# A change to a kernel

A Trainium2 kernel in Tile for eight cores. Each change is traced through the code before it is run; then its result is given, and at the end why.

## The inputs

From the reference program:

~~~python
kernel_name = 'mk_hybrid_d1_jaxref_r8_85569f'
~~~

The reference program's inputs, by name, type and shape, before any split over the cores:

~~~text
L0_attn_a_hidden_states: bfloat16 [2, 1024, 512]
L0_attn_a_Wq: bfloat16 [512, 512]
L0_attn_a_Wc: bfloat16 [512, 64]
L0_attn_a_Wk: bfloat16 [64, 512]
L0_attn_a_Wv: bfloat16 [64, 512]
L0_attn_a_Wo: bfloat16 [512, 512]
L0_attn_b_w_attn: bfloat16 [512, 1536]
L0_attn_b_b_attn: bfloat16 [1536]
L0_attn_b_w_proj: bfloat16 [512, 512]
L0_attn_b_b_proj: bfloat16 [512]
L0_ffn_lora_A: bfloat16 [8, 16, 512]
L0_ffn_lora_B: bfloat16 [8, 512, 16]
L0_ffn_W: bfloat16 [512, 512]
L0_ffn_bias: bfloat16 [512]
L0_ffn_lora_weights: bfloat16 [8]
~~~

## The kernel

This version passes the check below.

~~~python
import math
import ml_dtypes
import numpy as np
import concourse.bass as bass
import concourse.tile as tile
from concourse import mybir
from concourse.libnrt import PhysicalAddress, get_dma_mask_from_physical, logical_to_physical_core_id
BF = mybir.dt.bfloat16
F32 = mybir.dt.float32
HF = mybir.dt.float16
ALU = mybir.AluOpType
ACTF = mybir.ActivationFunctionType
POOL = mybir.EngineType.Pool
NODE = 128
EPS = 1e-5
CHUNKS = [(0, 4), (4, 2), (6, 2)]
SHIFT_A = 60.0
SHIFT_B = 50.0
RATE = 1.0
AHEAD = 4
LAG = 2
def input_shard_spec():
    return {}
def _phys(lg, par):
    return logical_to_physical_core_id(lg, par, trn_type="TRN2")
def _engines(ps, dsts, per):
    taken, out = 0, []
    for pd in dsts:
        free = get_dma_mask_from_physical(ps, pd) & ~taken
        mine = [e for e in range(16) if free >> e & 1][:per]
        assert len(mine) == per, (ps, pd, hex(free))
        m = sum(1 << e for e in mine)
        taken |= m
        out.append(m)
    return out
def _bf(a):
    return np.asarray(a, np.float32).astype(ml_dtypes.bfloat16)
def _tables():
    pos = np.arange(1024, dtype=np.float32)
    inv = (1.0 / np.float32(10000.0) ** (np.arange(0, 16, 2, dtype=np.float32) / np.float32(16))).astype(np.float32)
    fr = inv[:, None] * pos[None, :]
    cos16 = np.cos(np.concatenate([fr, fr], 0)).astype(np.float32)
    sin16 = np.sin(np.concatenate([fr, fr], 0)).astype(np.float32)
    sin16[:8] *= -1.0
    cos = np.tile(cos16, (8, 1))
    sin = np.tile(sin16, (8, 1))
    base = np.float32(2 ** (-2 ** (-(math.log2(32) - 3))))
    slopes = (base ** np.arange(1, 33, dtype=np.float32)).astype(np.float32)
    s16 = slopes * np.float32(16)
    s1 = _bf(s16).astype(np.float32)
    s2 = _bf(s16 - s1).astype(np.float32)
    ph, pl = np.floor(pos / 32) * 32, pos % 32
    qrow = np.stack([np.ones_like(pos)] * 3 + [ph, pl, ph, pl, np.zeros_like(pos)])
    krow = np.zeros((4, 8, 8, 1024), np.float32)
    for g in range(4):
        for i in range(8):
            h = 8 * g + i
            t = (s1[h].astype(np.float64) + s2[h].astype(np.float64)) * pos
            for j in range(3):
                krow[g, j, i] = _bf(t).astype(np.float32)
                t = t - krow[g, j, i]
            krow[g, 3:5, i] = -s1[h]
            krow[g, 5:7, i] = -s2[h]
    hm = np.zeros((128, 8), np.float32)
    for h in range(8):
        hm[16 * h:16 * h + 16, h] = 1.0
    return cos.astype(np.float16), sin.astype(np.float16), _bf(qrow), _bf(krow), _bf(np.eye(128)), hm
class Kern:
    def __init__(self, tc, ins, outs):
        self.tc, self.nc, self.ins, self.out = tc, tc.nc, ins, outs[0]
        self.i = {k.replace("L0_", ""): v for k, v in ins.items()}
    def sb(self, shape, dt, name):
        return self.pool.tile(shape, dt, name=name)
    def ms(self, shape, dt):
        return self.psum.tile(shape, dt, name="ms", tag="ms", bufs=2)
    def load(self):
        nc, I = self.nc, self.i
        cos, sin, qrow, krow, ident, hm = _tables()
        t = {n: nc.inline_tensor(a, name="tb_" + n) for n, a in
             dict(cos=cos, sin=sin, qrow=qrow, krow=krow, ident=ident, hm=hm).items()}
        sb = self.sb
        S, A = nc.sync, nc.scalar
        self.xt = sb([128, 8, 512], BF, "xt")
        self.id_t = sb([128, 128], BF, "ident")
        self.hm = sb([128, 8], F32, "hm")
        self.wq = sb([128, 4, 128], BF, "wq")
        self.wqr = sb([128, 4, 8, 2, 8], BF, "wqr")
        self.wc = sb([128, 4, 128], BF, "wc")
        self.wk = sb([128, 128], BF, "wk")
        self.wkr = sb([128, 8, 2, 8], BF, "wkr")
        self.wv = sb([128, 128], BF, "wv")
        self.cos = sb([128, 1024], HF, "cos")
        self.sin = sb([128, 1024], HF, "sin")
        self.ident = self.id_t[:]
        for w in (self.wc, self.wk, self.wv):
            nc.vector.memset(w[:], 0.0)
        for grp in range(2):
            lo = 64 * (1 - grp)
            nc.gpsimd.memset(self.qb[lo:lo + 64, grp, :], 0.0)
            nc.gpsimd.memset(self.kzb[lo:lo + 64, 4 * grp:4 * grp + 4, :].rearrange("p a c -> p (a c)"), 0.0)
        A.dma_start(out=self.id_t[:], in_=t["ident"][:, :])
        A.dma_start(out=self.wc[:, :, 0:64], in_=I["attn_a_Wc"][:, :].rearrange("(k p) c -> p k c", p=128))
        A.dma_start(out=self.cos[:], in_=t["cos"][:, :])
        A.dma_start(out=self.sin[:], in_=t["sin"][:, :])
        A.dma_start(out=self.hm[:], in_=t["hm"][:, :])
        pid = S.partition_id()
        g, b = pid % 4, pid // 4
        xr = I["attn_a_hidden_states"][:, :, :].rearrange("b (t p) d -> p (b t) d", p=128)
        cols = bass.ds(g * 128, 128)
        for i in range(2):
            S.dma_start(out=self.xt[:, 2 * i:2 * i + 2, :], in_=xr[:, bass.ds(b * 8 + 2 * i, 2), :])
        S.dma_start(out=self.wk[0:64, :], in_=I["attn_a_Wk"][:, cols])
        S.dma_start(out=self.wq[:], in_=I["attn_a_Wq"][:, cols].rearrange("(k p) c -> p k c", p=128))
        S.dma_start(out=self.wv[0:64, :], in_=I["attn_a_Wv"][:, cols])
        for i in range(2, 4):
            S.dma_start(out=self.xt[:, 2 * i:2 * i + 2, :], in_=xr[:, bass.ds(b * 8 + 2 * i, 2), :])
        self.xo = sb([128, 2, 512], BF, "xo")
        self.wo = sb([128, 4, 512], BF, "wo")
        self.wp = sb([128, 4, 512], BF, "wp")
        self.w = sb([128, 4, 512], BF, "w")
        self.la = sb([128, 512], BF, "la")
        self.lb = sb([128, 4, 8, 16], BF, "lb")
        self.lw = sb([128, 1], BF, "lw")
        self.br = sb([128, 2, 512], BF, "br")
        self.wat = sb([128, 4, 3, 128], BF, "wat")
        self.bqk = sb([128, 2], BF, "bqk")
        self.bv = sb([128, 128], BF, "bv")
        S.dma_start(out=self.w[:], in_=I["ffn_W"][:, :].rearrange("(o p) d -> p o d", p=128))
        S.dma_start(out=self.la[:], in_=I["ffn_lora_A"][:, :, :].rearrange("n r d -> (n r) d"))
        for o in range(4):
            S.dma_start(out=self.lb[:, o], in_=I["ffn_lora_B"][:, 128 * o:128 * o + 128, :].rearrange("n p r -> p n r"))
        for n in range(8):
            S.dma_start(out=self.lw[16 * n:16 * n + 16, :],
                        in_=I["ffn_lora_weights"][n:n + 1].rearrange("(a b) -> a b", b=1).broadcast_to([16, 1]))
        for s in range(2):
            S.dma_start(out=self.xo[:, s:s + 1, :], in_=xr[:, bass.ds(b * 8 + 4 * s + g, 1), :])
        S.dma_start(out=self.wo[:], in_=I["attn_a_Wo"][:, :].rearrange("(k p) c -> p k c", p=128))
        S.dma_start(out=self.br[:, 0, :], in_=I["ffn_bias"][:].rearrange("(a d) -> a d", a=1).broadcast_to([128, 512]))
        S.dma_start(out=self.br[:, 1, :], in_=I["attn_b_b_proj"][:].rearrange("(a d) -> a d", a=1).broadcast_to([128, 512]))
        war = I["attn_b_w_attn"][:, :].rearrange("(k p) (s c) -> p k s c", p=128, s=3)
        for s in (1, 0, 2):
            S.dma_start(out=self.wat[:, :, s, :], in_=war[:, :, s, cols])
        ba = I["attn_b_b_attn"][:].rearrange("(s c o) -> s c o", s=3, o=1)
        for s in range(2):
            S.dma_start(out=self.bqk[:, s:s + 1], in_=ba[s, cols, :])
        S.dma_start(out=self.bv[:], in_=I["attn_b_b_attn"][:].rearrange("(s a c) -> s a c", s=3, a=1)[2, :, cols].broadcast_to([128, 128]))
        for grp in range(2):
            lo = 64 * (1 - grp)
            S.dma_start(out=self.qb[lo:lo + 8, grp, :], in_=t["qrow"][:, :])
            S.dma_start(out=self.kzb[lo:lo + 8, 4 * grp:4 * grp + 4, :],
                        in_=t["krow"][bass.ds(g, 1), :, 4 * grp:4 * grp + 4, :].rearrange("o p a c -> (o p) a c"))
        S.dma_start(out=self.wp[:], in_=I["attn_b_w_proj"][:, :].rearrange("(k p) c -> p k c", p=128))
    def clear(self):
        G = self.nc.gpsimd
        G.memset(self.va[:].rearrange("p a b c -> p (a b) c")[:, :, 16:17], 1.0)
        G.memset(self.vb[:].rearrange("p a b c -> p (a b) c")[:, :, 16:17], 1.0)
        for f in self.fin:
            G.memset(f[:].rearrange("p a b c -> p (a b c)"), 0.0)
    def transpose_out(self, xn, dst, eng, dt=BF):
        nc = self.nc
        ps = self.ms([128, 4, 128], dt)
        ident = self.ident if dt == BF else self.ident_h[:]
        for k in range(4):
            nc.tensor.transpose(ps[:, k, :], xn[:, 128 * k:128 * k + 128], ident)
        if eng == "act":
            nc.scalar.copy(out=dst, in_=ps[:])
        else:
            nc.vector.tensor_copy(out=dst, in_=ps[:])
    def ln_pre(self, h):
        nc = self.nc
        st = self.wk_pool.tile([128, 4, 6], F32, name="st", tag="st")
        mv = self.wk_pool.tile([128, 4, 2], F32, name="mv", tag="mv")
        rs = self.wk_pool.tile([128, 4], F32, name="rs", tag="rs")
        for half in range(2):
            for j in (2 * half, 2 * half + 1):
                nc.vector.bn_stats(out=st[:, j, :], in_=self.xt[:, 4 * h + j, :])
                nc.vector.bn_aggr(out=mv[:, j, :], in_=st[:, j, :])
            sl = slice(2 * half, 2 * half + 2)
            if h == 0:
                nc.scalar.activation(out=rs[:, sl], in_=mv[:, sl, 1], func=ACTF.Ln, bias=self.eps[:])
                nc.scalar.activation(out=rs[:, sl], in_=rs[:, sl], func=ACTF.Exp, scale=-0.5)
            else:
                nc.vector.tensor_scalar(out=rs[:, sl], in0=mv[:, sl, 1], scalar1=EPS, scalar2=None, op0=ALU.add)
                nc.gpsimd.tensor_tensor(out=rs[:, sl], in0=rs[:, sl], in1=self.mhalf[:].broadcast_to([128, 2]), op=ALU.pow)
        yield 2
        for j in range(4):
            xn = self.wk_pool.tile([128, 512], HF, name="xn", tag="xn")
            nc.vector.tensor_scalar(out=xn[:], in0=self.xt[:, 4 * h + j, :], scalar1=mv[:, j, 0:1], scalar2=rs[:, j:j + 1],
                                    op0=ALU.subtract, op1=ALU.mult)
            t = 4 * h + j
            self.transpose_out(xn, self.lnT[:, :, 128 * t:128 * t + 128], "act" if h == 0 else "dve", HF)
            yield 1
    def evac(self, out, in_, h):
        if h == 0:
            self.nc.scalar.copy(out=out, in_=in_)
        else:
            self.nc.vector.tensor_copy(out=out, in_=in_)
    def lat(self, h):
        nc = self.nc
        ps = self.ms([128, 512], F32)
        for k in range(4):
            nc.tensor.matmul(ps[:], lhsT=self.wc[:, k, :], rhs=self.lnT[:, k, 512 * h:512 * h + 512], start=k == 0, stop=k == 3)
            if k < 3:
                yield 0
        self.evac(self.latT[:, 512 * h:512 * h + 512], ps[:], h)
        yield 2
    def rope(self, get, dst, h):
        nc = self.nc
        sl = slice(512 * h, 512 * h + 512)
        t = []
        for v, tab in enumerate((self.cos, self.sin)):
            ps = self.ms([128, 512], F32)
            for _ in get(v, ps):
                yield 0
            x = self.wk_pool.tile([128, 512], F32, name=f"t{v}", tag=f"t{v}")
            nc.vector.tensor_tensor(out=x[:], in0=ps[:], in1=tab[:, sl], op=ALU.mult)
            t.append(x)
            yield 1
        nc.vector.tensor_tensor(out=dst, in0=t[0][:], in1=t[1][:], op=ALU.add)
    def q_a(self, h):
        nc = self.nc
        def get(v, ps):
            for k in range(4):
                w = self.wq[:, k, :] if v == 0 else self.wqr[:, k].rearrange("p a b c -> p (a b c)")
                nc.tensor.matmul(ps[:], lhsT=w, rhs=self.lnT[:, k, 512 * h:512 * h + 512], start=k == 0, stop=k == 3)
                if k < 3:
                    yield
        yield from self.rope(get, self.qa[:, 512 * h:512 * h + 512], h)
    def k_a(self, h):
        nc = self.nc
        def get(v, ps):
            w = self.wk[:] if v == 0 else self.wkr[:].rearrange("p a b c -> p (a b c)")
            nc.tensor.matmul(ps[:], lhsT=w, rhs=self.latT[:, 512 * h:512 * h + 512], start=True, stop=True)
            return ()
        kc = self.wk_pool.tile([128, 512], HF, name="kc", tag="kc", bufs=2)
        yield from self.rope(get, kc[:], h)
        self.kc_a[h] = kc
    def kz_a(self, h, hs):
        for i in hs:
            self.nc.vector.tensor_scalar(out=self.kza[:, i, 512 * h:512 * h + 512], in0=self.kc_a[h][:], scalar1=self.hm[:, i:i + 1],
                                         scalar2=None, op0=ALU.mult)
    def v_a(self, h):
        nc = self.nc
        ps = self.ms([128, 4, 128], F32)
        for j in range(4):
            t = 4 * h + j
            nc.tensor.matmul(ps[:, j, :], lhsT=self.latT[:, 128 * t:128 * t + 128], rhs=self.wv[:], start=True, stop=True)
        self.evac(self.va[:, 4 * h:4 * h + 4, :, 0:16], ps[:].rearrange("p t (h d) -> p t h d", h=8), h)
        yield 1
    def prep_early(self):
        nc = self.nc
        self.ident_h = self.sb([128, 128], HF, "identh")
        nc.scalar.copy(out=self.ident_h[:], in_=self.ident)
        for half in range(2):
            nc.gpsimd.tensor_copy(out=self.wkr[:, :, half, :],
                                  in_=self.wk[:].rearrange("p (h s d) -> p h s d", h=8, s=2)[:, :, 1 - half, :])
        for half in range(2):
            nc.gpsimd.tensor_copy(out=self.wqr[:, :, :, half, :],
                                  in_=self.wq[:].rearrange("p k (h s d) -> p k h s d", h=8, s=2)[:, :, :, 1 - half, :])
    def prep_lora(self):
        nc = self.nc
        self.lbT = self.sb([128, 512], BF, "lbT")
        self.weff = self.sb([128, 4, 512], BF, "weff")
        lw32 = self.sb([128, 1], F32, "lw32")
        nc.vector.tensor_scalar(out=lw32[:], in0=self.lw[:], scalar1=2.0, scalar2=None, op0=ALU.mult)
        ps = self.ms([128, 512], BF)
        for o in range(4):
            nc.tensor.transpose(ps[:, 128 * o:128 * o + 128], self.lb[:, o].rearrange("p n r -> p (n r)"), self.ident)
        nc.vector.tensor_scalar(out=self.lbT[:], in0=ps[:], scalar1=lw32[:], scalar2=None, op0=ALU.mult)
        self.bqk32 = self.sb([128, 2], F32, "bqk32")
        nc.vector.tensor_copy(out=self.bqk32[:], in_=self.bqk[:])
        yield 1
        for d in range(4):
            ps = self.ms([128, 512], F32)
            nc.tensor.matmul(ps[:], lhsT=self.la[:, 128 * d:128 * d + 128], rhs=self.lbT[:], start=True, stop=False, skip_group_check=True)
            yield 0
            for o in range(4):
                nc.tensor.matmul(ps[:, 128 * o:128 * o + 128], lhsT=self.w[:, o, 128 * d:128 * d + 128], rhs=self.ident,
                                 start=False, stop=o == 3, skip_group_check=True)
            nc.vector.tensor_copy(out=self.weff[:, d, :], in_=ps[:])
            yield 1
    def sc(self):
        return self.psum.tile([128, 2, 512], F32, name="sc", tag="sc", bufs=2)
    def units(self, ph):
        us = []
        for c, (t0, nt) in enumerate(CHUNKS):
            nh = 4 // nt
            nhg = 8 // nh
            last = 7 if ph == "a" else t0 + nt - 1
            order = [(hg, kt) for hg in range(nhg) for kt in range(last + 1)]
            if ph == "a" and c == 0:
                order = [(hg, kt) for half in range(2) for hg in range(nhg) for kt in range(4 * half, 4 * half + 4)]
            for hg, kt in order:
                us.append(dict(ph=ph, c=c, t0=t0, nt=nt, nh=nh, hg=hg, hs=range(hg * nh, hg * nh + nh), kt=kt,
                               qs=t0 if ph == "a" else max(t0, kt),
                               bank=(ph, c, hg // 4), off=68 * (hg % 4), first=kt == 0 and hg % 4 == 0, last=kt == last,
                               end=kt == last and hg == nhg - 1, begin=kt == 0 and hg == 0))
        return us
    def S(self, u):
        nc = self.nc
        sc = u["sc"] = self.psum.tile([128, 512], F32, name="sc", tag="sc", bufs=4)
        n = 128 * (u["t0"] + u["nt"] - u["qs"])
        u["n"], u["W"] = n, 128 * u["nt"]
        for i, h in enumerate(u["hs"]):
            o = sc[:, i * u["W"]:i * u["W"] + n]
            kt = slice(128 * u["kt"], 128 * u["kt"] + 128)
            q = slice(128 * u["qs"], 128 * u["qs"] + n)
            kz, qq = (self.kza, self.qa[:, q]) if u["ph"] == "a" else (self.kzb, self.qb[:, h // 4, q])
            nc.tensor.matmul(o, lhsT=kz[:, h, kt], rhs=qq, start=True, stop=True, skip_group_check=True)
    def E(self, u):
        nc = self.nc
        n, W, nh = u["n"], u["W"], u["nh"]
        p = u["p"] = self.wk_pool.tile([128, 512], BF, name="pt", tag="pt", bufs=8)
        src = u["sc"][:].rearrange("p (h w) -> p h w", w=W)[:, :, 0:n]
        dst = p[:].rearrange("p (h w) -> p h w", w=W)[:, :, 0:n]
        if u["ph"] == "a":
            nc.scalar.activation(out=dst, in_=src, func=ACTF.Exp, scale=0.25, bias=-SHIFT_A)
        else:
            nc.scalar.activation(out=dst, in_=src, func=ACTF.Exp, scale=1.0 / 16.0, bias=-SHIFT_B)
            if u["kt"] >= u["t0"]:
                d = dst[:, :, 0:128]
                nc.gpsimd.affine_select(out=d, in_=d, pattern=[[0, nh], [1, 128]], compare_op=ALU.is_ge, fill=self.zero,
                                        base=0, channel_multiplier=-1)
    def PV(self, u):
        nc = self.nc
        first = u["first"]
        if first:
            self.pvs[u["bank"]] = self.psum.tile([128, 512], F32, name="pv", tag="pv", bufs=2)
        pv = self.pvs[u["bank"]]
        v = self.va if u["ph"] == "a" else self.vb
        d = u["qs"] - u["t0"]
        for i, h in enumerate(u["hs"]):
            for j in range(d, u["nt"]):
                idx = u["off"] + 17 * (j * u["nh"] + i)
                nc.tensor.matmul(pv[:, idx:idx + 17],
                                 lhsT=u["p"][:, i * u["W"] + 128 * (j - d):i * u["W"] + 128 * (j - d) + 128],
                                 rhs=v[:, u["kt"], h, :], start=first, stop=u["last"], skip_group_check=True)
                first = False
        if u["last"]:
            self.norm(u)
        if u["end"]:
            self.att_out(u["ph"], u["c"])
    def norm(self, u):
        nc = self.nc
        nt, nh = u["nt"], u["nh"]
        c0 = (64 if u["ph"] == "b" else 0) + 8 * u["t0"] + u["hg"] * 4
        rc = self.rc[:, c0:c0 + 4]
        pv = self.pvs[u["bank"]][:, u["off"]:u["off"] + 68].rearrange("p (x e) -> p x e", e=17)
        nc.vector.reciprocal(out=rc, in_=pv[:, :, 16])
        dst = self.at[u["ph"]][:, u["t0"]:u["t0"] + nt, u["hg"] * nh:u["hg"] * nh + nh, :]
        nc.vector.tensor_tensor(out=dst, in0=pv[:, :, 0:16].rearrange("p (j h) d -> p j h d", h=nh),
                                in1=rc.rearrange("p (j h o) -> p j h o", h=nh, o=1).broadcast_to([128, nt, nh, 16]), op=ALU.mult)
    def att_out(self, ph, c):
        nc = self.nc
        t0, nt = CHUNKS[c]
        ps = self.ms([128, 4, 128], BF)
        for j in range(nt):
            nc.tensor.transpose(ps[:, j, :], self.at[ph][:, t0 + j].rearrange("p h d -> p (h d)"), self.ident)
        nc.vector.tensor_copy(out=self.atT[ph][:, t0:t0 + nt, :], in_=ps[:, 0:nt, :])
        self.send_tiles(ph, c)
    def arms(self):
        for arm in self.tc.SwitchCoreId([POOL], n=4 * NODE):
            r = arm.logical % 8
            base = (arm.logical - r) % NODE
            par = arm.node_id_4 & 1
            yield arm, r, [_phys(base + j, par) for j in range(8)]
    def tr(self, src, dst, pd, m, sem):
        pa = PhysicalAddress.from_phys(pd)
        return bass.RemoteDMATransfer(dma_engine_mask=m, src=src, dst=bass.Dst(dst, rid=pa.rid, pnc=pa.pnc, write_sem=sem.sem))
    def send_tiles(self, ph, c):
        t0, nt = CHUNKS[c]
        sem, recv = self.sem[ph][c], self.a2[ph][c]
        for arm, r, ps in self.arms():
            own = [ps[r // 4 * 4 + j] for j in range(4)]
            ms = _engines(arm.pa.phys, own, 4)
            self.cc.remote_dma_fused([self.tr(self.atT[ph][:, t0 + (j - t0) % nt, :], recv[:, r % 4, :], own[j], ms[j], sem)
                                      for j in range(4)])
    def recv_tiles(self, ph, c):
        self.cc.wait_inc(self.sem[ph][c], 16, acquire=[self.a2[ph][c][:]])
    def send_ln(self, c):
        t0, nt = CHUNKS[c]
        sem = self.sem["g"][c]
        for arm, r, ps in self.arms():
            if r % 4 in [(t0 + j) % 4 for j in range(nt)]:
                dst = [ps[r // 4 * 4 + j] for j in range(4)]
                ms = _engines(arm.pa.phys, dst, 4)
                t = 4 * (t0 // 4) + r % 4
                self.cc.remote_dma_fused([self.tr(self.l2o[c][:], self.l2[c][:, t - t0], dst[j], ms[j], sem) for j in range(4)])
    def recv_ln(self, c):
        self.cc.wait_inc(self.sem["g"][c], 4 * CHUNKS[c][1], acquire=[self.l2[c][:]])
    def send_out(self, c):
        t0, nt = CHUNKS[c]
        sem = self.sem["o"][c]
        recv = self.fin[c]
        for arm, r, ps in self.arms():
            if r % 4 in [(t0 + j) % 4 for j in range(nt)]:
                m = _engines(arm.pa.phys, [ps[0]], 8)
                j = r % 4 - t0 % 4
                self.cc.remote_dma_fused([self.tr(self.x4[c][:], recv[:, r // 4, j], ps[0], m[0], sem)])
            if r == 0:
                self.cc.wait_inc(sem, 2 * nt * 8, acquire=[recv[:]])
    def store(self, c):
        t0, nt = CHUNKS[c]
        for b in range(2):
            self.nc.sync.dma_start(out=self.out[b, 128 * t0:128 * (t0 + nt), :].rearrange("(t p) d -> p t d", p=128),
                                   in_=self.fin[c][:, b])
    def ln_tile(self, x, name):
        nc = self.nc
        st = self.wk_pool.tile([128, 6], F32, name="st1", tag="st1")
        mv = self.wk_pool.tile([128, 2], F32, name="mv1", tag="mv1")
        rs = self.wk_pool.tile([128, 1], F32, name="rs1", tag="rs1")
        nc.vector.bn_stats(out=st[:], in_=x[:])
        nc.vector.bn_aggr(out=mv[:], in_=st[:])
        nc.vector.tensor_scalar(out=mv[:, 1:2], in0=mv[:, 1:2], scalar1=EPS, scalar2=None, op0=ALU.add)
        nc.gpsimd.tensor_tensor(out=rs[:], in0=mv[:, 1:2], in1=self.mhalf[:], op=ALU.pow)
        xn = self.wk_pool.tile([128, 512], BF, name="xn1", tag="xn1")
        nc.vector.tensor_scalar(out=xn[:], in0=x[:], scalar1=mv[:, 0:1], scalar2=rs[:], op0=ALU.subtract, op1=ALU.mult)
        return xn
    def lin(self, lhs, w):
        nc = self.nc
        ps = self.ms([128, 512], F32)
        for k in range(4):
            nc.tensor.matmul(ps[:], lhsT=lhs(k), rhs=w[:, k, :], start=k == 0, stop=k == 3)
            if k < 3:
                yield 0
        return ps
    def padd(self, x, which, name):
        y = self.wk_pool.tile([128, 512], F32, name=name, tag=name, bufs=2)
        self.nc.vector.tensor_tensor(out=y[:], in0=x[:], in1=self.br[:, which, :], op=ALU.add)
        return y
    def ffn(self, xn, res, dst):
        nc = self.nc
        lT = self.wk_pool.tile([128, 4, 128], BF, name="lT", tag="lT")
        self.transpose_out(xn, lT[:], "dve")
        yield 1
        ps = yield from self.lin(lambda k: lT[:, k, :], self.weff)
        nc.vector.tensor_tensor(out=dst[:], in0=ps[:], in1=res[:], op=ALU.add)
    def mid(self, c):
        nc = self.nc
        slot = 0 if c == 0 else 1
        self.recv_tiles("a", c)
        ps = yield from self.lin(lambda k: self.a2["a"][c][:, k, :], self.wo)
        x1 = self.wk_pool.tile([128, 512], F32, name="x1", tag="x1", bufs=2)
        nc.vector.tensor_tensor(out=x1[:], in0=ps[:], in1=self.xo[:, slot, :], op=ALU.add)
        xn = self.ln_tile(x1, "m1")
        x1b = self.padd(x1, 0, "x1b")
        yield 5
        x2 = self.wk_pool.tile([128, 512], F32, name="x2", tag="x2", bufs=2)
        yield from self.ffn(xn, x1b, x2)
        xn = self.ln_tile(x2, "m2")
        self.nc.vector.tensor_tensor(out=self.x2[c][:], in0=x2[:], in1=self.br[:, 1, :], op=ALU.add)
        yield 5
        self.transpose_out(xn, self.l2o[c][:], "dve")
        self.send_ln(c)
        yield 8
        self.recv_ln(c)
        yield from self.qkv(c)
    def qkv(self, c):
        nc = self.nc
        t0, nt = CHUNKS[c]
        n = 128 * nt
        sl = slice(128 * t0, 128 * t0 + n)
        l2 = self.l2[c]
        for s in (1, 0):
            ps = self.ms([128, 512], F32)
            for k in range(4):
                nc.tensor.matmul(ps[:, 0:n], lhsT=self.wat[:, k, s, :], rhs=l2[:, :, k, :], start=k == 0, stop=k == 3)
                if k < 3 and (nt == 4 or k == 1):
                    yield 0
            if s == 0:
                for grp in range(2):
                    r = slice(64 * grp, 64 * grp + 64)
                    nc.vector.tensor_scalar(out=self.qb[r, grp, sl], in0=ps[r, 0:n], scalar1=self.bqk32[r, 0:1], scalar2=None, op0=ALU.add)
            else:
                kc = self.wk_pool.tile([128, 512], BF, name="kcb", tag="kcb", bufs=2)
                nc.vector.tensor_scalar(out=kc[:, 0:n], in0=ps[:, 0:n], scalar1=self.bqk32[:, 1:2], scalar2=None, op0=ALU.add)
                for i in range(8):
                    r = slice(64 * (i // 4), 64 * (i // 4) + 64)
                    nc.vector.tensor_scalar(out=self.kzb[r, i, sl], in0=kc[r, 0:n], scalar1=self.hm[r, i:i + 1],
                                            scalar2=None, op0=ALU.mult)
            yield 1
        ps = self.ms([128, 4, 128], F32)
        for j in range(nt):
            for k in range(4):
                nc.tensor.matmul(ps[:, j, :], lhsT=l2[:, j, k, :], rhs=self.wat[:, k, 2, :], start=k == 0, stop=k == 3)
            if j < nt - 1:
                yield 0
        nc.vector.tensor_tensor(out=self.vb[:, t0:t0 + nt, :, 0:16], in0=ps[:, 0:nt].rearrange("p t (h d) -> p t h d", h=8),
                                in1=self.bv[:].rearrange("p (o h d) -> p o h d", o=1, h=8).broadcast_to([128, nt, 8, 16]), op=ALU.add)
        yield 1
    def tail(self, c):
        nc = self.nc
        self.recv_tiles("b", c)
        ps = yield from self.lin(lambda k: self.a2["b"][c][:, k, :], self.wp)
        x3 = self.wk_pool.tile([128, 512], F32, name="x3", tag="x3", bufs=2)
        nc.vector.tensor_tensor(out=x3[:], in0=ps[:], in1=self.x2[c][:], op=ALU.add)
        xn = self.ln_tile(x3, "m3")
        x3b = self.padd(x3, 0, "x3b")
        yield 5
        yield from self.ffn(xn, x3b, self.x4[c])
        self.send_out(c)
        self.store(c)
        yield 1
    def run(self):
        tc, nc = self.tc, self.nc
        with (
            tc.sbuf_pool(name="sb", bufs=1) as self.pool,
            tc.sbuf_pool(name="wkp", bufs=2) as self.wk_pool,
            tc.tile_pool(name="ps", bufs=1, space=bass.MemoryType.PSUM) as self.psum,
        ):
            sb = self.sb
            self.eps = sb([128, 1], F32, "eps")
            self.mhalf = sb([128, 1], F32, "mhalf")
            self.pvs = {}
            self.zt = sb([128, 512], BF, "zt")
            nc.gpsimd.memset(self.zt[:], 0.0)
            self.rc = sb([128, 128], F32, "rc")
            self.lnT = sb([128, 4, 1024], HF, "lnT")
            self.latT = sb([128, 1024], HF, "latT")
            self.qa = sb([128, 1024], HF, "qa")
            self.kza = sb([128, 8, 1024], HF, "kza")
            self.va = sb([128, 8, 8, 17], BF, "va")
            self.vb = sb([128, 8, 8, 17], BF, "vb")
            self.qb = sb([128, 2, 1024], BF, "qb")
            self.kzb = sb([128, 8, 1024], BF, "kzb")
            self.kc_a = {}
            self.at = {p: sb([128, 8, 8, 16], BF, "at" + p) for p in "ab"}
            self.atT = {p: sb([128, 8, 128], BF, "atT" + p) for p in "ab"}
            self.a2 = {p: [sb([128, 4, 128], BF, f"a2{p}{c}") for c in range(3)] for p in "ab"}
            self.l2o = [sb([128, 4, 128], BF, f"l2o{c}") for c in range(3)]
            self.l2 = [sb([128, nt, 4, 128], BF, f"l2_{c}") for c, (_, nt) in enumerate(CHUNKS)]
            self.x2 = [sb([128, 512], F32, f"x2_{c}") for c in range(3)]
            self.x4 = [sb([128, 512], BF, f"x4_{c}") for c in range(3)]
            self.fin = [sb([128, 2, nt, 512], BF, f"fin{c}") for c, (_, nt) in enumerate(CHUNKS)]
            nc.vector.memset(self.eps[:], EPS)
            nc.vector.memset(self.mhalf[:], -0.5)
            nc.scalar.preload_act_table_set("natural_log_exp_and_others")
            self.load()
            self.prep_early()
            self.clear()
            self.zero = nc.gpsimd.to_reg(0.0)
            shared = [t[:] for p in "ab" for t in self.a2[p]] + [t[:] for t in self.l2] + [t[:] for t in self.fin]
            with tc.collective(replica_groups=[list(range(8))], shared_outs=shared, sems=12) as self.cc:
                s = self.cc.sems
                self.sem = {"a": s[0:3], "b": s[3:6], "g": s[6:9], "o": s[9:12]}
                with tc.manual_schedule(engines={mybir.EngineType.PE, mybir.EngineType.Activation, mybir.EngineType.DVE, POOL}):
                    self.body()
    def warm(self, n):
        ps = self.ms([128, 512], F32)
        for _ in range(n):
            self.nc.tensor.matmul(ps[:], lhsT=self.zt[:, 0:128], rhs=self.zt[:], start=True, stop=True)
    def body(self):
        def go(gen, n=0):
            for _ in gen:
                pass
        self.warm(16)
        g = self.ln_pre(0)
        next(g)
        for _ in range(4):
            next(g)
            self.warm(2)
        go(self.lat(0))
        self.warm(2)
        qg = self.q_a(0)
        while next(qg) == 0:
            pass
        go(self.k_a(0))
        self.kz_a(0, range(2))
        go(qg)
        go(self.v_a(0))
        def half1():
            self.kz_a(0, (2, 3))
            yield from self.ln_pre(1)
            self.kz_a(0, range(4, 8))
            yield from self.lat(1)
            yield from self.k_a(1)
            self.kz_a(1, range(2))
            yield from self.v_a(1)
            for i in range(2, 8, 2):
                self.kz_a(1, [i, i + 1])
                yield 1
            yield from self.q_a(1)
            yield from self.prep_lora()
        us = self.units("a") + self.units("b")
        N = len(us)
        end = {(u["ph"], u["c"]): k for k, u in enumerate(us) if u["end"]}
        starts = {0: [half1()]}
        mids = [self.mid(c) for c in range(3)]
        for c in range(3):
            starts.setdefault(end["a", c] + LAG + 5, []).append(mids[c])
        for c in range(2):
            starts.setdefault(end["b", c] + LAG + 6, []).append(self.tail(c))
        active = []
        hold = None
        credit = 0.0
        def step(item, k):
            nonlocal hold
            r = next(item[0], None)
            hold = item if r == 0 else None
            if r is None:
                active.remove(item)
            elif r > 1:
                item[1] = k + r
            return r is not None
        def finish(item, k):
            while item in active and step(item, k):
                pass
        for u in us[:AHEAD]:
            self.S(u)
        for k, u in enumerate(us):
            self.E(u)
            if k + AHEAD < N:
                nxt = us[k + AHEAD]
                if nxt["ph"] == "b" and nxt["begin"]:
                    while hold is not None and hold[0] is not mids[nxt["c"]]:
                        step(hold, k)
                    for it in [a for a in active if a[0] is mids[nxt["c"]]]:
                        finish(it, k)
                self.S(nxt)
            if k >= LAG:
                self.PV(us[k - LAG])
            active += [[g_, k] for g_ in starts.pop(k, [])]
            credit = min(credit + RATE * u["n"] * u["nh"] / 512, 2.0)
            while credit >= 1.0:
                item = hold or next((a for a in active if a[1] <= k), None)
                if item is None:
                    break
                step(item, k)
                credit -= 1.0
        for u in us[-LAG:]:
            self.PV(u)
        for it in list(active):
            finish(it, N)
        for _ in self.tail(2):
            pass
def kernel(tc, ins, outs):
    Kern(tc, ins, outs).run()
~~~

## The check

Each version is built for the chip and then run in the instruction-level simulator with its race detector on. The run must end, and the outputs must be finite and agree with the reference within bounds. A version can fail by a data race, a semaphore race, a deadlock, NaN or inf, wrong values, a read of memory that it has not written, or a refusal by the build. The simulator fills memory that was never written with NaN and refuses most reads of bytes that still belong to an earlier tile. Tile gives a tile its slot at its first write; tiles of one tag take their slots in the order in which the code first writes them, while other ready work may be reordered; a deadlock over slots is found when the kernel is built.

## Change 1, to the kernel above

~~~diff
--- before.py
+++ after.py
@@ -182,14 +182,17 @@
             else:
                 nc.vector.tensor_scalar(out=rs[:, sl], in0=mv[:, sl, 1], scalar1=EPS, scalar2=None, op0=ALU.add)
                 nc.gpsimd.tensor_tensor(out=rs[:, sl], in0=rs[:, sl], in1=self.mhalf[:].broadcast_to([128, 2]), op=ALU.pow)
-        yield 2
-        for j in range(4):
-            xn = self.wk_pool.tile([128, 512], HF, name="xn", tag="xn")
-            nc.vector.tensor_scalar(out=xn[:], in0=self.xt[:, 4 * h + j, :], scalar1=mv[:, j, 0:1], scalar2=rs[:, j:j + 1],
-                                    op0=ALU.subtract, op1=ALU.mult)
-            t = 4 * h + j
-            self.transpose_out(xn, self.lnT[:, :, 128 * t:128 * t + 128], "act" if h == 0 else "dve", HF)
-            yield 1
+            yield 1.6
+        xn = {}
+        for j in range(5):
+            if j < 4:
+                xn[j] = self.wk_pool.tile([128, 512], HF, name="xn", tag="xn", bufs=3)
+                nc.vector.tensor_scalar(out=xn[j][:], in0=self.xt[:, 4 * h + j, :], scalar1=mv[:, j, 0:1], scalar2=rs[:, j:j + 1],
+                                        op0=ALU.subtract, op1=ALU.mult)
+            if j > 0:
+                t = 4 * h + j - 1
+                self.transpose_out(xn[j - 1], self.lnT[:, :, 128 * t:128 * t + 128], "act" if h == 0 else "dve", HF)
+            yield 0.9
     def evac(self, out, in_, h):
         if h == 0:
             self.nc.scalar.copy(out=out, in_=in_)
@@ -203,7 +206,7 @@
             if k < 3:
                 yield 0
         self.evac(self.latT[:, 512 * h:512 * h + 512], ps[:], h)
-        yield 2
+        yield 1.0
     def rope(self, get, dst, h):
         nc = self.nc
         sl = slice(512 * h, 512 * h + 512)
@@ -215,7 +218,7 @@
             x = self.wk_pool.tile([128, 512], F32, name=f"t{v}", tag=f"t{v}")
             nc.vector.tensor_tensor(out=x[:], in0=ps[:], in1=tab[:, sl], op=ALU.mult)
             t.append(x)
-            yield 1
+            yield 0.3
         nc.vector.tensor_tensor(out=dst, in0=t[0][:], in1=t[1][:], op=ALU.add)
     def q_a(self, h):
         nc = self.nc
@@ -226,6 +229,7 @@
                 if k < 3:
                     yield
         yield from self.rope(get, self.qa[:, 512 * h:512 * h + 512], h)
+        self.done.add(("q", h))
     def k_a(self, h):
         nc = self.nc
         def get(v, ps):
@@ -237,6 +241,7 @@
         self.kc_a[h] = kc
     def kz_a(self, h, hs):
         for i in hs:
+            self.done.add(("k", h, i))
             self.nc.vector.tensor_scalar(out=self.kza[:, i, 512 * h:512 * h + 512], in0=self.kc_a[h][:], scalar1=self.hm[:, i:i + 1],
                                          scalar2=None, op0=ALU.mult)
     def v_a(self, h):
@@ -246,7 +251,8 @@
             t = 4 * h + j
             nc.tensor.matmul(ps[:, j, :], lhsT=self.latT[:, 128 * t:128 * t + 128], rhs=self.wv[:], start=True, stop=True)
         self.evac(self.va[:, 4 * h:4 * h + 4, :, 0:16], ps[:].rearrange("p t (h d) -> p t h d", h=8), h)
-        yield 1
+        self.done.add(("v", h))
+        yield 0.5
     def prep_early(self):
         nc = self.nc
         self.ident_h = self.sb([128, 128], HF, "identh")
@@ -269,7 +275,7 @@
         nc.vector.tensor_scalar(out=self.lbT[:], in0=ps[:], scalar1=lw32[:], scalar2=None, op0=ALU.mult)
         self.bqk32 = self.sb([128, 2], F32, "bqk32")
         nc.vector.tensor_copy(out=self.bqk32[:], in_=self.bqk[:])
-        yield 1
+        yield 1.2
         for d in range(4):
             ps = self.ms([128, 512], F32)
             nc.tensor.matmul(ps[:], lhsT=self.la[:, 128 * d:128 * d + 128], rhs=self.lbT[:], start=True, stop=False, skip_group_check=True)
@@ -278,7 +284,7 @@
                 nc.tensor.matmul(ps[:, 128 * o:128 * o + 128], lhsT=self.w[:, o, 128 * d:128 * d + 128], rhs=self.ident,
                                  start=False, stop=o == 3, skip_group_check=True)
             nc.vector.tensor_copy(out=self.weff[:, d, :], in_=ps[:])
-            yield 1
+            yield 0.5
     def sc(self):
         return self.psum.tile([128, 2, 512], F32, name="sc", tag="sc", bufs=2)
     def units(self, ph):
@@ -338,8 +344,6 @@
                 first = False
         if u["last"]:
             self.norm(u)
-        if u["end"]:
-            self.att_out(u["ph"], u["c"])
     def norm(self, u):
         nc = self.nc
         nt, nh = u["nt"], u["nh"]
@@ -352,12 +356,14 @@
                                 in1=rc.rearrange("p (j h o) -> p j h o", h=nh, o=1).broadcast_to([128, nt, nh, 16]), op=ALU.mult)
     def att_out(self, ph, c):
         nc = self.nc
+        yield 1.0
         t0, nt = CHUNKS[c]
         ps = self.ms([128, 4, 128], BF)
         for j in range(nt):
             nc.tensor.transpose(ps[:, j, :], self.at[ph][:, t0 + j].rearrange("p h d -> p (h d)"), self.ident)
         nc.vector.tensor_copy(out=self.atT[ph][:, t0:t0 + nt, :], in_=ps[:, 0:nt, :])
         self.send_tiles(ph, c)
+        yield 3.2
     def arms(self):
         for arm in self.tc.SwitchCoreId([POOL], n=4 * NODE):
             r = arm.logical % 8
@@ -404,7 +410,7 @@
         for b in range(2):
             self.nc.sync.dma_start(out=self.out[b, 128 * t0:128 * (t0 + nt), :].rearrange("(t p) d -> p t d", p=128),
                                    in_=self.fin[c][:, b])
-    def ln_tile(self, x, name):
+    def ln_tile(self, x):
         nc = self.nc
         st = self.wk_pool.tile([128, 6], F32, name="st1", tag="st1")
         mv = self.wk_pool.tile([128, 2], F32, name="mv1", tag="mv1")
@@ -413,6 +419,7 @@
         nc.vector.bn_aggr(out=mv[:], in_=st[:])
         nc.vector.tensor_scalar(out=mv[:, 1:2], in0=mv[:, 1:2], scalar1=EPS, scalar2=None, op0=ALU.add)
         nc.gpsimd.tensor_tensor(out=rs[:], in0=mv[:, 1:2], in1=self.mhalf[:], op=ALU.pow)
+        yield 2.2
         xn = self.wk_pool.tile([128, 512], BF, name="xn1", tag="xn1")
         nc.vector.tensor_scalar(out=xn[:], in0=x[:], scalar1=mv[:, 0:1], scalar2=rs[:], op0=ALU.subtract, op1=ALU.mult)
         return xn
@@ -432,27 +439,28 @@
         nc = self.nc
         lT = self.wk_pool.tile([128, 4, 128], BF, name="lT", tag="lT")
         self.transpose_out(xn, lT[:], "dve")
-        yield 1
+        yield 0.9
         ps = yield from self.lin(lambda k: lT[:, k, :], self.weff)
         nc.vector.tensor_tensor(out=dst[:], in0=ps[:], in1=res[:], op=ALU.add)
     def mid(self, c):
         nc = self.nc
         slot = 0 if c == 0 else 1
+        yield from self.att_out("a", c)
         self.recv_tiles("a", c)
         ps = yield from self.lin(lambda k: self.a2["a"][c][:, k, :], self.wo)
         x1 = self.wk_pool.tile([128, 512], F32, name="x1", tag="x1", bufs=2)
         nc.vector.tensor_tensor(out=x1[:], in0=ps[:], in1=self.xo[:, slot, :], op=ALU.add)
-        xn = self.ln_tile(x1, "m1")
+        xn = yield from self.ln_tile(x1)
         x1b = self.padd(x1, 0, "x1b")
-        yield 5
+        yield 0.8
         x2 = self.wk_pool.tile([128, 512], F32, name="x2", tag="x2", bufs=2)
         yield from self.ffn(xn, x1b, x2)
-        xn = self.ln_tile(x2, "m2")
+        xn = yield from self.ln_tile(x2)
         self.nc.vector.tensor_tensor(out=self.x2[c][:], in0=x2[:], in1=self.br[:, 1, :], op=ALU.add)
-        yield 5
+        yield 0.8
         self.transpose_out(xn, self.l2o[c][:], "dve")
         self.send_ln(c)
-        yield 8
+        yield 4.0
         self.recv_ln(c)
         yield from self.qkv(c)
     def qkv(self, c):
@@ -478,7 +486,7 @@
                     r = slice(64 * (i // 4), 64 * (i // 4) + 64)
                     nc.vector.tensor_scalar(out=self.kzb[r, i, sl], in0=kc[r, 0:n], scalar1=self.hm[r, i:i + 1],
                                             scalar2=None, op0=ALU.mult)
-            yield 1
+            yield 0.5
         ps = self.ms([128, 4, 128], F32)
         for j in range(nt):
             for k in range(4):
@@ -487,20 +495,21 @@
                 yield 0
         nc.vector.tensor_tensor(out=self.vb[:, t0:t0 + nt, :, 0:16], in0=ps[:, 0:nt].rearrange("p t (h d) -> p t h d", h=8),
                                 in1=self.bv[:].rearrange("p (o h d) -> p o h d", o=1, h=8).broadcast_to([128, nt, 8, 16]), op=ALU.add)
-        yield 1
+        yield 0.5
     def tail(self, c):
         nc = self.nc
+        yield from self.att_out("b", c)
         self.recv_tiles("b", c)
         ps = yield from self.lin(lambda k: self.a2["b"][c][:, k, :], self.wp)
         x3 = self.wk_pool.tile([128, 512], F32, name="x3", tag="x3", bufs=2)
         nc.vector.tensor_tensor(out=x3[:], in0=ps[:], in1=self.x2[c][:], op=ALU.add)
-        xn = self.ln_tile(x3, "m3")
+        xn = yield from self.ln_tile(x3)
         x3b = self.padd(x3, 0, "x3b")
-        yield 5
+        yield 0.8
         yield from self.ffn(xn, x3b, self.x4[c])
         self.send_out(c)
         self.store(c)
-        yield 1
+        yield 0.5
     def run(self):
         tc, nc = self.tc, self.nc
         with (
@@ -512,6 +521,7 @@
             self.eps = sb([128, 1], F32, "eps")
             self.mhalf = sb([128, 1], F32, "mhalf")
             self.pvs = {}
+            self.done = set()
             self.zt = sb([128, 512], BF, "zt")
             nc.gpsimd.memset(self.zt[:], 0.0)
             self.rc = sb([128, 128], F32, "rc")
@@ -556,8 +566,9 @@
         self.warm(16)
         g = self.ln_pre(0)
         next(g)
-        for _ in range(4):
-            next(g)
+        next(g)
+        next(g)
+        for _ in g:
             self.warm(2)
         go(self.lat(0))
         self.warm(2)
@@ -570,41 +581,54 @@
         go(self.v_a(0))
         def half1():
             self.kz_a(0, (2, 3))
-            yield from self.ln_pre(1)
-            self.kz_a(0, range(4, 8))
+            g = self.ln_pre(1)
+            yield next(g)
+            self.kz_a(0, (4, 5))
+            yield next(g)
+            self.kz_a(0, (6, 7))
+            yield from g
             yield from self.lat(1)
             yield from self.k_a(1)
             self.kz_a(1, range(2))
             yield from self.v_a(1)
             for i in range(2, 8, 2):
                 self.kz_a(1, [i, i + 1])
-                yield 1
+                yield 0.5
             yield from self.q_a(1)
             yield from self.prep_lora()
         us = self.units("a") + self.units("b")
         N = len(us)
         end = {(u["ph"], u["c"]): k for k, u in enumerate(us) if u["end"]}
-        starts = {0: [half1()]}
+        h1 = half1()
+        starts = {0: [h1]}
         mids = [self.mid(c) for c in range(3)]
         for c in range(3):
-            starts.setdefault(end["a", c] + LAG + 5, []).append(mids[c])
+            starts.setdefault(end["a", c] + LAG, []).append(mids[c])
         for c in range(2):
-            starts.setdefault(end["b", c] + LAG + 6, []).append(self.tail(c))
+            starts.setdefault(end["b", c] + LAG, []).append(self.tail(c))
         active = []
+        now = 0.0
         hold = None
         credit = 0.0
-        def step(item, k):
-            nonlocal hold
+        def step(item):
+            nonlocal hold, now
             r = next(item[0], None)
             hold = item if r == 0 else None
             if r is None:
                 active.remove(item)
-            elif r > 1:
-                item[1] = k + r
+            elif r > 0:
+                item[1] = now + r
             return r is not None
-        def finish(item, k):
-            while item in active and step(item, k):
+        def finish(item):
+            while item in active and step(item):
                 pass
+        def need(*keys):
+            for key in keys:
+                while key not in self.done:
+                    if hold is not None and hold[0] is not h1:
+                        step(hold)
+                    else:
+                        step(next(a for a in active if a[0] is h1))
         for u in us[:AHEAD]:
             self.S(u)
         for k, u in enumerate(us):
@@ -613,24 +637,32 @@
                 nxt = us[k + AHEAD]
                 if nxt["ph"] == "b" and nxt["begin"]:
                     while hold is not None and hold[0] is not mids[nxt["c"]]:
-                        step(hold, k)
+                        step(hold)
                     for it in [a for a in active if a[0] is mids[nxt["c"]]]:
-                        finish(it, k)
+                        finish(it)
+                if nxt["ph"] == "a":
+                    need(("q", nxt["c"] > 0), *[("k", nxt["kt"] // 4, h) for h in nxt["hs"]])
                 self.S(nxt)
             if k >= LAG:
+                if us[k - LAG]["ph"] == "a":
+                    need(("v", us[k - LAG]["kt"] // 4))
                 self.PV(us[k - LAG])
-            active += [[g_, k] for g_ in starts.pop(k, [])]
-            credit = min(credit + RATE * u["n"] * u["nh"] / 512, 2.0)
+            active += [[g_, now] for g_ in starts.pop(k, [])]
+            cols = u["n"] * u["nh"]
+            steps = 0
+            credit = min(credit + RATE * cols / 512, 1.99)
             while credit >= 1.0:
-                item = hold or next((a for a in active if a[1] <= k), None)
+                item = hold or next((a for a in active if a[1] <= now), None)
                 if item is None:
                     break
-                step(item, k)
+                step(item)
+                steps += 1
                 credit -= 1.0
+            now += max(cols * 0.000833 + 0.051, cols * 0.00071 + 0.27 * steps)
         for u in us[-LAG:]:
             self.PV(u)
         for it in list(active):
-            finish(it, N)
+            finish(it)
         for _ in self.tail(2):
             pass
 def kernel(tc, ins, outs):
~~~

### Trace

1. Hunks in order.
- `ln_pre`: a yield after each half. The normalise/transposes loop becomes a skewed `range(5)` with `xn` in a dict, tag "xn" at `bufs=3`.
- `lat`, `rope`, `v_a`, `prep_lora`, `kz` loop, `qkv`, `ffn`, `tail`: yields become fractional microseconds.
- `q_a`, `kz_a`, `v_a`: `self.done.add(...)`.
- `PV` no longer calls `att_out`. `att_out` becomes a generator (tag "ms", `at`, `atT`, `sem[ph][c]`) called at the head of `mid` and `tail`.
- `ln_tile`: generator, with a yield between the pow and the `xn1` write (tags mv1, rs1, xn1).
- `body`: `now` clock, `need`, earlier `starts`, changed prologue calls.

2. Prologue of `ln_pre(0)`. The new `yield 1.6` is indented inside `for half`. The first two `next(g)` issue statistics for j=0,1 and j=2,3. The third issues `xn[0]`. `for _ in g` then gives j=1..4, each ending in a transpose of `xn[j-1]` and `warm(2)`. At j=4 only `xn[3]` is transposed, to t=4h+3, so all four column blocks of `lnT` are written before `go(self.lat(0))`. At most two `xn` tiles are live against three slots.

3. Space. The pool "sb" adds to 149,984 bytes per partition: 106,304 declared in `run`, 38,240 in `load` and 5,440 in the two preps. The work pool with three `xn` slots adds about 48,640. The total of 198,624 is about 14 KiB under the about 208 KiB that the Trainium skill's SBUF page leaves. PSUM is unchanged: ms 2, sc 4, pv 2, eight banks.

4. Are the keys of `need` matched? The query is `("q", nxt["c"] > 0)`, a bool, while the set holds `("q", 0)` and `("q", 1)`. False equals 0 and hashes alike, so they match. Chunk 0 reads query columns 0..511 (half 0), chunks 1 and 2 read half 1. Keys `("k", kt//4, h)` match `("k", h, i)`. `kz_a` adds the key before the instruction, but both happen without a yield between, so `S` is traced after the write. `("v", h)` comes after the evacuation.

5. First trips of `need`. Initial `S` covers us[0..3], hg=0, kt 0..3: head 0 of `kza`, written by `kz_a(0, range(2))`; `go(qg)` has written `qa`. At k=0, nxt is us[4], head 1, present, so `need` does not look for h1 before it is active. At k=4 head 2 is needed; the first step of h1 at k=0 issued heads 2 and 3. At k=28, nxt=us[32], kt=4: `need(("k",1,0))` drives h1 through `lat(1)`, `k_a(1)`, `kz_a(1, range(2))`. At k=34 `need(("v",1))` precedes PV of us[32]. At k=60 `need(("q",1))` precedes us[64]. Can `next(a for a ...)` find nothing? Every key is added before h1 ends, so a missing key implies that h1 is still active.

6. `weff` before its read. After k=60 at the latest h1 is in `prep_lora`, beyond its first yield of 1.2. Full units take at least 0.478, so the wait is about three units, then four rounds of one zero step and a 0.5 wait: about unit 75. h1 stands first in `active`. mid 0 enters at k=65 and must wait 1.0+3.2+2.2+0.8+0.9 = 8.1, about 17 units, plus three zero steps of `lin`, before it evaluates `self.weff`: about unit 85. The attribute exists and all four blocks are written.

7. `att_out` reads. `end` is 63, 95, 127 for "a" and 159, 183, 215 for "b". Starts are end+2: 65, 97, 129, 161, 185. At such k, `PV(us[k-LAG])` runs `norm` on the last unit before `active +=`, so `at` is complete when the transposes are issued. `tail(2)` runs after the trailing PVs. Chunks use disjoint tile ranges of `at`, `atT` and `rc`, so an outstanding send does not meet a later write.

8. Do slots of tags mv1, rs1, xn1, lT, x1 run out, now that `ln_tile` is suspended with mv1 and rs1 live? These have two slots. A third live holder would wait for a reader later in the manual order, a deadlock. Gates: mid 0 is forced complete at k=124 (us[128]), mid 1 at k=156 (us[160]), mid 2 at k=180 (us[184]). mid 2 begins at 129, tail 0 at 161, tail 1 at 185. Pairs that can overlap are therefore mid0/mid1, mid1/mid2, mid2/tail0, tail0/tail1. With three waits and a few zero steps tail 0 needs some 25 to 35 units, and no third generator exists beside the last pair. Two holders fit two slots.

9. Could one generator cycle a tag twice while another holds one slot? Between the m1 and m2 calls of a mid lie at least 0.8, 0.9 and a `lin`, longer than the other's 2.2 window when priorities are close. Even otherwise only two tiles are live at once, and the slot is given at first write from what is free.

10. `ms`: two banks. Every tile that crosses a yield crosses only `yield 0`, and `hold` forces the same item next, in the credit loop and in `need` (`hold[0] is not h1` steps the holder; otherwise h1). The b gate drains a foreign hold first. `PV` no longer takes an ms tile while one is held. At the end, tail 1 from k=185 has about 30 units for roughly 9 microseconds of waits and 6 zero steps, so it is finished or nearly so; a leftover is finished in turn, and nobody else then holds a bank.

11. Semaphores. Send and wait stay in the same generator in that order: `send_tiles`, yield 3.2, `recv_tiles`, and `send_ln` before `recv_ln`. Each sem has one chunk and phase; counts 16, 4·nt and 2·nt·8 are untouched. All cores trace the same Pool order, each wait stands after its matching send call in the code, and the sends depend only on earlier program text, so no cross-core cycle forms. The arrivals write each arrival buffer once; `fin` is also cleared by `clear` before the collective opens.

12. Call forms. All three `ln_tile` calls use `yield from` and one argument. `att_out` is delegated to in both callers. `now` is bound before `step` and declared nonlocal. `r > 0` records fractional waits; `get` in `q_a` yields None but `rope` turns it into 0. `while next(qg) == 0` stops at 0.3. `kc` has two slots for `kc_a[0]` and `kc_a[1]`, both read in half1.

13. Forecast: no fault stands. The riskiest new access is the suspended `mv1`/`rs1` pair in `ln_tile`, closed by the b gate `finish(it)`, which limits overlap to two generators. Next is `self.weff` in mid 0, closed by `need` at k=60 and h1's place at the head of `active`. The version is expected to pass.

Verdict before the run: it passes the check (chance of passing: 86 in 100).

### Result

The version passed the check.

## Why change 1 passed

A near version read memory that it had not written, or went out of bounds:

~~~text
concourse.bass_interp.WorkerFailure: Worker process crashed during simulation: 1 (exit code 1), 2 (exit code 1), 3 (exit code 1), 4 (exit code 1), 5 (exit code 1), 6 (exit code 1), 7 (exit code 1), 8 (exit code 1)
Worker 1 raised RuntimeError: Attempt to read data for sbuf tensor kza_111 (id: 13) accessed memory that's uninitialized
(The other workers' errors are in this exception's `raised`, and on stderr.)
~~~

From that version to this one (the hunks that bear on the fault; 2 others are left out):

~~~diff
--- before.py
+++ after.py
@@ -241,4 +242,5 @@
     def kz_a(self, h, hs):
         for i in hs:
+            self.done.add(("k", h, i))
             self.nc.vector.tensor_scalar(out=self.kza[:, i, 512 * h:512 * h + 512], in0=self.kc_a[h][:], scalar1=self.hm[:, i:i + 1],
                                          scalar2=None, op0=ALU.mult)
@@ -519,4 +522,5 @@
             self.mhalf = sb([128, 1], F32, "mhalf")
             self.pvs = {}
+            self.done = set()
             self.zt = sb([128, 512], BF, "zt")
             nc.gpsimd.memset(self.zt[:], 0.0)
@@ -578,6 +582,10 @@
         def half1():
             self.kz_a(0, (2, 3))
-            yield from self.ln_pre(1)
-            self.kz_a(0, range(4, 8))
+            g = self.ln_pre(1)
+            yield next(g)
+            self.kz_a(0, (4, 5))
+            yield next(g)
+            self.kz_a(0, (6, 7))
+            yield from g
             yield from self.lat(1)
             yield from self.k_a(1)
@@ -592,5 +600,6 @@
         N = len(us)
         end = {(u["ph"], u["c"]): k for k, u in enumerate(us) if u["end"]}
-        starts = {0: [half1()]}
+        h1 = half1()
+        starts = {0: [h1]}
         mids = [self.mid(c) for c in range(3)]
         for c in range(3):
@@ -614,4 +623,11 @@
             while item in active and step(item):
                 pass
+        def need(*keys):
+            for key in keys:
+                while key not in self.done:
+                    if hold is not None and hold[0] is not h1:
+                        step(hold)
+                    else:
+                        step(next(a for a in active if a[0] is h1))
         for u in us[:AHEAD]:
             self.S(u)
@@ -625,6 +641,10 @@
                     for it in [a for a in active if a[0] is mids[nxt["c"]]]:
                         finish(it)
+                if nxt["ph"] == "a":
+                    need(("q", nxt["c"] > 0), *[("k", nxt["kt"] // 4, h) for h in nxt["hs"]])
                 self.S(nxt)
             if k >= LAG:
+                if us[k - LAG]["ph"] == "a":
+                    need(("v", us[k - LAG]["kt"] // 4))
                 self.PV(us[k - LAG])
             active += [[g_, now] for g_ in starts.pop(k, [])]
~~~

The easiest break is the read of `self.kza` by `S`. `half1` writes heads 2 to 7 at a pace set by `now`, while `S(nxt)` follows the unit count. The guard is `need(("q", nxt["c"] > 0), *[("k", nxt["kt"] // 4, h) for h in nxt["hs"]])` just before `self.S(nxt)`. If a key is missing, it steps `h1` until `kz_a` has added the key, and the write follows before the next yield.

The near version lacks `need` and leaves heads 4 to 7 to `self.kz_a(0, range(4, 8))`, after all of `ln_pre(1)`. By hand count, the steps of `h1` fall at k=0, 4, 8 and 10, the last issuing j=1. At k=12 `S` takes us[16], head 4, kt 0, before that trip's step, so its matmul precedes the write in program order. The message names `kza_111` and uninitialized memory. By that count head 4 is the first unwritten read; the message itself names only the tensor.

Here `self.kz_a(0, (4, 5))` runs at k=4 and `(6, 7)` at k=8, before their reads at k=12 and k=20. In this schedule that move alone removes the fault, and `need` finds every key already set; it would force the write if the pace slipped. The deciding rule comes from the message and the stated check: unwritten bytes may as a rule not be read. No wait that Tile adds can help a read placed before its writer.

On a chip. No chip run of this version is shown, and a pass in the simulator leaves that open.

The trace in hindsight. Steps 4 and 5 rightly tie `need` to the writes, but the earlier `kz_a` calls in `half1` decided this pass, since `need` never has to step. They tested heads 0 to 2 and the second half, but not us[16] at k=12, the first failing read next door by the count.
Step 5 is false in "drives h1 through `lat(1)`, `k_a(1)`": by the `now` arithmetic h1 reaches `kz_a(1, range(2))` at k=25, so `need` at k=28 steps nothing.
Step 8 gives tail 0 three waits; the code gives it six (1.0, 3.2, 2.2, 0.8, 0.9 and 0.5).
Step 13 names the `mv1`/`rs1` pair as the riskiest access; the access that broke in the near run was `kza`.
The space sums and unit ends recount correctly. The run settles the doubts of steps 6, 8 and 10 for this schedule.

To carry over. When a generator paced by a modelled clock writes tiles that a fixed unit order reads, find for every head and half the trip that writes it and the trip that reads it. Then check that a key set with the write forces the generator forward before the read.
